# A change to a kernel

A Trainium2 kernel in Tile for eight cores. Each change is traced through the code before it is run; then its result is given, and at the end why.

## The inputs

From the reference program:

~~~python
kernel_name = 'mk_adaln_d1_jaxref_r4_c55e5d'
_drawn_inputs = setup_float32
def setup_float32(seed: int=0):
    np.random.seed(seed)
    _w = jnp.asarray
    def _L0_attn_setup():
        import jax, jax.numpy as jnp
        import numpy as np
        B, T = (4, 512)
        D_MODEL = 256
        N_HEADS = 8
        HEAD_DIM = 64
        KV_LRANK = 64
        def _orthogonalize_per_head(w):
            chunks = w.reshape(N_HEADS, HEAD_DIM, D_MODEL)
            def ns(m):
                A = m @ m.T
                Bm = 1.5 * jnp.eye(HEAD_DIM, dtype=m.dtype) - 0.5 * A
                return Bm @ m
            return jax.vmap(ns)(chunks).reshape(w.shape)
        key = jax.random.key(0)
        ks = jax.random.split(key, 6)
        def lin(k, out_dim, in_dim):
            bound = 1.0 / np.sqrt(in_dim)
            return jax.random.uniform(k, (out_dim, in_dim), jnp.float32, -bound, bound)
        Wq = _orthogonalize_per_head(lin(ks[0], N_HEADS * HEAD_DIM, D_MODEL))
        return {'x': jax.random.normal(ks[1], (B, T, D_MODEL), jnp.float32), 'Wq': Wq, 'Wkv_down': lin(ks[2], KV_LRANK, D_MODEL), 'Wk_up': lin(ks[3], N_HEADS * HEAD_DIM, KV_LRANK), 'Wv_up': lin(ks[4], N_HEADS * HEAD_DIM, KV_LRANK), 'Wo': lin(ks[5], D_MODEL, N_HEADS * HEAD_DIM)}
    _L0_attn_in = _L0_attn_setup()
    def _L0_ffn_setup():
        import jax, jax.numpy as jnp
        import numpy as np
        R = 64
        key = jax.random.key(0)
        k1, k2, k3 = jax.random.split(key, 3)
        B, S, D_IN, D_OUT = (8, 1024, 256, 256)
        x = jax.random.normal(k1, (B, S, D_IN), dtype=jnp.float32)
        weight = jax.random.normal(k2, (D_OUT, D_IN), dtype=jnp.float32) * (1.0 / np.sqrt(D_IN))
        disha = jax.random.normal(k3, (R, D_OUT), dtype=jnp.float32) * 0.01
        return {'x': x, 'weight': weight, 'disha': disha}
    _L0_ffn_in = _L0_ffn_setup()
    _L0_c = _w((lambda *s: np.random.randn(*s).astype(np.float32) * 0.05)(16, 256))
    _L0_wmod = _w((lambda *s: np.random.randn(*s).astype(np.float32) * 0.05)(256, 6 * 256) * 256 ** (-0.5))
    _d = {'L0_attn_x': _L0_attn_in['x'], 'L0_attn_Wq': _L0_attn_in['Wq'], 'L0_attn_Wkv_down': _L0_attn_in['Wkv_down'], 'L0_attn_Wk_up': _L0_attn_in['Wk_up'], 'L0_attn_Wv_up': _L0_attn_in['Wv_up'], 'L0_attn_Wo': _L0_attn_in['Wo'], 'L0_ffn_weight': _L0_ffn_in['weight'], 'L0_ffn_disha': _L0_ffn_in['disha'], 'L0_c': _L0_c, 'L0_wmod': _L0_wmod}
    _x0 = _d['L0_attn_x']
    _d['L0_attn_x'] = jax.random.normal(jax.random.fold_in(jax.random.key(0), 1), (16, 1024, 256), dtype=_x0.dtype)
    del _x0
    return _d
def setup_float32(seed=0):
    import zlib
    import numpy as np
    out = dict(_drawn_inputs(seed))
    spreads = {}
    factors = {'L0_attn_Wq': 8.0,
     'L0_attn_Wkv_down': 8.0,
     'L0_attn_Wk_up': 8.0,
     'L0_attn_Wv_up': 8.0,
     'L0_attn_Wo': 8.0,
     'L0_ffn_weight': 5.997,
     'L0_ffn_disha': 37.496}
    for name, (base, spread) in spreads.items():
        noise = np.random.default_rng([zlib.crc32(name.encode()), seed]).standard_normal(out[name].shape)
        drawn = base * np.exp(spread * noise) if base else spread * noise
        out[name] = jnp.asarray(drawn.astype(out[name].dtype))
    for name, factor in factors.items():
        out[name] = (out[name] * factor).astype(out[name].dtype)
    return out
def setup_inputs():
    return {k: jnp.asarray(v).astype(jnp.bfloat16) for k, v in setup_float32(0).items()}
~~~

## The kernel

This version passes the check below.

~~~python
import concourse.tile as tile
from concourse import bass, mybir
from concourse.libnrt import (
    PhysicalAddress,
    get_dma_mask_from_physical,
    logical_to_physical_core_id,
)
from concourse.masks import make_identity
F32 = mybir.dt.float32
F16 = mybir.dt.float16
BF = mybir.dt.bfloat16
ACT = mybir.ActivationFunctionType
ALU = mybir.AluOpType
AX = mybir.AxisListType
ENG = mybir.EngineType
N_B = 2
EPS = 1e-5
def input_shard_spec():
    eight = ("core_a", "core_b", "hbm")
    return {
        "L0_attn_x": (eight, None, None),
        "L0_c": (eight, None),
    }
def kernel(tc, ins, outs):
    nc = tc.nc
    x = ins["L0_attn_x"]
    out = outs[0]
    with (
        tc.sbuf_pool(name="const", bufs=1) as const,
        tc.sbuf_pool(name="work", bufs=2) as work,
        tc.psum_pool(name="mx", bufs=2) as mxp,
        tc.psum_pool(name="sp", bufs=1) as sp,
        tc.psum_pool(name="acc", bufs=2) as accp,
    ):
        _body(tc, nc, ins, x, out, const, work, mxp, sp, accp)
def _body(tc, nc, ins, x, out, const, work, mxp, sp, accp):
    V, S, G, T = nc.vector, nc.scalar, nc.gpsimd, nc.tensor
    def ring():
        return mxp.tile([128, 2, 512], F32, tag="mx", name="mx")
    def acc(shape, dt=F32):
        return accp.tile(shape, dt, tag="acc", name="acc")
    warm = const.tile([128, 512], F16, name="warm")
    V.memset(warm[:], 0.0)
    def keep_warm(n, cols=512):
        t = ring()
        for _ in range(n):
            T.matmul(
                t[:, 0, 0:cols], lhsT=warm[:, 0:128], rhs=warm[:, 0:cols],
                start=True, stop=True,
            )
    xs = [const.tile([128, 4, 256], BF, name=f"x_{f}") for f in range(4)]
    def load_x(f):
        b, qh = divmod(f, 2)
        nc.sync.dma_start(
            xs[f][:],
            x[b, qh * 512 : (qh + 1) * 512, :].rearrange("(p t) d -> p t d", t=4),
        )
    cT = const.tile([128, 2, N_B], BF, name="cT")
    with nc.allow_non_contiguous_dma(reason="512 values of c, transposed"):
        for b in range(N_B):
            nc.scalar.dma_start(
                cT[:, :, b], ins["L0_c"][b, :].rearrange("(k p) -> p k", p=128)
            )
    S.preload_act_table_set("natural_log_exp_and_others")
    load_x(0)
    load_x(1)
    wd = const.tile([64, 256], BF, name="wd")
    nc.sync.dma_start(wd[:], ins["L0_attn_Wkv_down"][:, :])
    wmod = const.tile([128, 2, 1536], BF, name="wmod")
    wmod_v = ins["L0_wmod"].rearrange("(k p) n -> p k n", p=128)
    nc.sync.dma_start(wmod[:, :, 0:512], wmod_v[:, :, 0:512])
    wq = const.tile([128, 4, 256], BF, name="wq")
    nc.sync.dma_start(wq[:], ins["L0_attn_Wq"].rearrange("(k p) n -> p k n", p=128))
    wk = const.tile([128, 4, 64], BF, name="wk")
    nc.sync.dma_start(wk[:], ins["L0_attn_Wk_up"].rearrange("(k p) n -> p k n", p=128))
    load_x(2)
    load_x(3)
    nc.sync.dma_start(wmod[:, :, 512:1536], wmod_v[:, :, 512:1536])
    wo = const.tile([128, 2, 512], BF, name="wo")
    nc.sync.dma_start(wo[:], ins["L0_attn_Wo"].rearrange("(k p) n -> p k n", p=128))
    wv = const.tile([128, 4, 64], BF, name="wv")
    nc.sync.dma_start(wv[:], ins["L0_attn_Wv_up"].rearrange("(k p) n -> p k n", p=128))
    wf = const.tile([128, 2, 256], BF, name="wf")
    nc.sync.dma_start(wf[:], ins["L0_ffn_weight"].rearrange("(k p) n -> p k n", p=128))
    dish = const.tile([128, 256], BF, name="dish")
    for i in range(2):
        nc.sync.dma_start(dish[i * 64 : (i + 1) * 64, :], ins["L0_ffn_disha"][:, :])
    idf = const.tile([128, 128], F32, name="idf")
    make_identity(nc, idf[:])
    id16 = const.tile([128, 128], F16, name="id16")
    G.tensor_copy(id16[:], idf[:])
    idb = const.tile([128, 128], BF, name="idb")
    G.tensor_copy(idb[:], idf[:])
    ones = const.tile([128, 128], F16, name="ones")
    G.memset(ones[:], 0.0)
    G.memset(ones[0:1, :], 16.0)
    G.memset(ones[64:65, :], 16.0)
    N_M = 2
    mrow = []
    m16 = []
    for i in range(N_M):
        t = const.tile([128, 512], F16, name=f"mrow{i}")
        G.memset(t[:], 0.0)
        mrow.append(t)
        t = const.tile([128, 32], F16, name=f"m16_{i}")
        G.memset(t[:], 0.0)
        m16.append(t)
    def stats(src, mv, k):
        st = work.tile([128, 6], F32, tag="bnst", name="bnst", bufs=4)
        V.bn_stats(st[:], src)
        V.bn_aggr(mv[:, k, :], st[:])
    def rstd_of(mv, rs, ks):
        ln = work.tile([128, 8], F32, tag="lnv", name="lnv")
        S.activation(ln[:, ks], mv[:, ks, 1], ACT.Ln, bias=eps_t[:, 0:1])
        S.activation(rs[:, ks], ln[:, ks], ACT.Exp, scale=-0.5)
    eps_t = const.tile([128, 1], F32, name="eps_t")
    V.memset(eps_t[:], EPS)
    xn = [None, None]
    lnst = {}
    def ln1_stats(b, half):
        if half == 0:
            mv = work.tile([128, 8, 2], F32, tag="mv1", name="mv1")
            rs = work.tile([128, 8], F32, tag="rs1", name="rs1")
            nb = work.tile([128, 8], F32, tag="nb1", name="nb1")
            lnst[b] = mv, rs, nb
            xn[b] = work.tile([128, 8, 256], F16, tag="xn", name="xn", bufs=1)
        mv, rs, nb = lnst[b]
        for k in range(half * 4, half * 4 + 4):
            stats(xs[b * 2 + half][:, k % 4, :], mv, k)
        ks = slice(half * 4, half * 4 + 4)
        rstd_of(mv, rs, ks)
        V.scalar_tensor_tensor(
            nb[:, ks], mv[:, ks, 0], -1.0, rs[:, ks], ALU.mult, ALU.mult
        )
    def ln1_norm(b, half, on_act):
        mv, rs, nb = lnst[b]
        for i in range(4):
            k = half * 4 + i
            src = xs[b * 2 + half][:, i, :]
            if i in on_act:
                S.activation(
                    xn[b][:, k, :], src, ACT.Identity,
                    scale=rs[:, k : k + 1], bias=nb[:, k : k + 1],
                )
            else:
                V.tensor_scalar(
                    xn[b][:, k, :], src, mv[:, k, 0:1], rs[:, k : k + 1],
                    ALU.subtract, ALU.mult,
                )
    sil = const.tile([128, 2, N_B], F32, name="sil")
    sil_b = const.tile([128, 3, 2, N_B], BF, name="sil_b")
    modT = const.tile([128, 4, 2, N_B], F32, name="modT")
    gate = const.tile([128, 2, N_B, 256], F32, name="gate")
    def silu_c():
        cf = work.tile([128, 2, N_B], F32, tag="cf", name="cf", bufs=1)
        V.tensor_copy(cf[:], cT[:])
        e = work.tile([128, 2, N_B], F32, tag="ce", name="ce", bufs=1)
        V.tensor_scalar_max(e[:], cf[:], -80.0)
        S.activation(e[:], e[:], ACT.Exp, scale=-1.0)
        V.tensor_scalar_add(e[:], e[:], 1.0)
        V.reciprocal(e[:], e[:])
        V.tensor_mul(sil[:], cf[:], e[:])
        rem = work.tile([128, 2, N_B], F32, tag="crem", name="crem", bufs=1)
        V.tensor_copy(sil_b[:, 0], sil[:])
        V.tensor_sub(rem[:], sil[:], sil_b[:, 0])
        V.tensor_copy(sil_b[:, 1], rem[:])
        V.tensor_sub(rem[:], rem[:], sil_b[:, 1])
        V.tensor_copy(sil_b[:, 2], rem[:])
        G.tensor_copy(rep[:], sil_b[:].unsqueeze(4).to_broadcast([128, 3, 2, N_B, 128]))
    rep = work.tile([128, 3, 2, N_B, 128], BF, tag="x1b", name="silrep", bufs=1)
    def modulation_T(js):
        ps = acc([128, 2, 2, N_B])
        for i, j in enumerate(js):
            blk = (0, 1, 3, 4)[j]
            for c in range(2):
                n = 0
                for k in range(2):
                    for s in range(2):
                        T.matmul(
                            ps[:, i, c, :],
                            lhsT=wmod[:, k, blk * 256 + c * 128 : blk * 256 + (c + 1) * 128],
                            rhs=sil_b[:, s, k, :],
                            start=n == 0, stop=n == 3,
                        )
                        n += 1
        for i, j in enumerate(js):
            V.tensor_scalar_add(modT[:, j], ps[:, i], float(j % 2))
    scratch = []
    def gates(b, j):
        ps = acc([128, 256])
        blk = (2, 5)[j]
        n = 0
        for k in range(2):
            for s in range(3):
                T.matmul(
                    ps[:], lhsT=rep[:, s, k, b, :],
                    rhs=wmod[:, k, blk * 256 : (blk + 1) * 256],
                    start=n == 0, stop=n == 5,
                )
                n += 1
        if not scratch:
            scratch.append(work.tile([128, 4, 256], F32, tag="xn", name="scr", bufs=1))
        g = scratch[0][:, j, :]
        S.copy(g, ps[:])
        pos = work.tile([128, 256], F32, tag="oT", name="gpos")
        neg = work.tile([128, 256], F32, tag="oT", name="gneg")
        G.tensor_scalar_max(pos[:], g, 0.25)
        G.tensor_scalar_min(neg[:], g, -0.25)
        G.tensor_scalar(g, g, 0.0, None, ALU.is_ge)
        G.tensor_sub(pos[:], pos[:], neg[:])
        G.tensor_mul(pos[:], pos[:], g)
        G.tensor_add(gate[:, j, b, :], pos[:], neg[:])
    wdT = const.tile([128, 2, 128], F16, name="wdT")
    A = const.tile([128, 2, 4, 2, 64], F16, name="A")
    Bg = [const.tile([128, 4, 256], F16, name=f"Bg{b}") for b in range(N_B)]
    sbrow = [const.tile([128, 256], F32, name=f"sbrow{b}") for b in range(N_B)]
    avg = const.tile([128, 128], F16, name="avg")
    G.memset(avg[:], 1.0 / 256.0)
    W2g = [const.tile([128, 2, 256], F16, name=f"W2g{b}") for b in range(N_B)]
    def weights_q():
        ps = acc([128, 2, 64], BF)
        for k in range(2):
            T.transpose(ps[:, k, :], wd[:, k * 128 : (k + 1) * 128], idb[0:64, 0:64])
        for i in range(2):
            S.copy(wdT[:, :, i * 64 : (i + 1) * 64], ps[:])
        pa = ring()
        for h in range(2):
            for c in range(2):
                for p in range(4):
                    T.matmul(
                        pa[:, h, c * 256 + p * 64 : c * 256 + (p + 1) * 64],
                        lhsT=wq[h * 64 : (h + 1) * 64, p, c * 128 : (c + 1) * 128],
                        rhs=wk[h * 64 : (h + 1) * 64, p, :],
                        start=True, stop=True,
                    )
        for h in range(2):
            S.mul(
                A[:, :, :, h, :],
                pa[:, h, :].rearrange("d (c p r) -> d c p r", c=2, p=4),
                0.125,
            )
    woT = const.tile([128, 4, 256], BF, name="woT")
    W2 = const.tile([128, 2, 256], F32, name="W2")
    Bw = {}
    def w_oT(half):
        ps = acc([128, 2, 256], BF)
        for j in range(2):
            for o in range(2):
                T.transpose(
                    ps[:, j, o * 128 : (o + 1) * 128],
                    wo[:, o, (half * 2 + j) * 128 : (half * 2 + j + 1) * 128],
                    idb[:],
                )
        S.copy(woT[:, half * 2 : half * 2 + 2, :], ps[:])
    def w_2():
        ps = acc([128, 2, 256], BF)
        for c in range(2):
            for o in range(2):
                T.transpose(
                    ps[:, c, o * 128 : (o + 1) * 128],
                    wf[:, o, c * 128 : (c + 1) * 128], idb[:],
                )
        S.copy(W2[:], ps[:])
        G.tensor_tensor(
            W2[:], W2[:], dish[:].unsqueeze(1).to_broadcast([128, 2, 256]), ALU.add
        )
    def w_B(half):
        if half == 0:
            Bw[0] = const.tile([128, 4, 256], F16, name="Bw")
        pb = acc([128, 2, 256])
        for j in range(2):
            p = half * 2 + j
            for h in range(2):
                hs = slice(h * 64, (h + 1) * 64)
                T.matmul(
                    pb[hs, j, :],
                    lhsT=wv[hs, p, :], rhs=woT[hs, p, :], start=True, stop=True,
                )
        S.copy(Bw[0][:, half * 2 : half * 2 + 2, :], pb[:])
    def w_Bg(b):
        for half in range(2):
            hs = slice(half * 2, half * 2 + 2)
            G.tensor_tensor(
                Bg[b][:, hs], Bw[0][:, hs],
                gate[:, 0, b, :].unsqueeze(1).to_broadcast([128, 2, 256]), ALU.mult,
            )
    wg_ = {}
    def w_f0(b):
        wg = work.tile([128, 2, 256], F32, tag="x1h", name="wg", bufs=1)
        wg_[b] = wg
        G.tensor_tensor(
            wg[:], W2[:],
            gate[:, 1, b, :].unsqueeze(1).to_broadcast([128, 2, 256]), ALU.mult,
        )
        w16 = work.tile([128, 2, 256], F16, tag="w16", name="w16", bufs=1)
        G.tensor_copy(w16[:], wg[:])
        rep2 = work.tile([128, 2, 128], F16, tag="sbrep", name="sbrep", bufs=1)
        G.tensor_copy(rep2[:], modT[:, 2, :, b].unsqueeze(2).to_broadcast([128, 2, 128]))
        for c in range(2):
            G.tensor_scalar(
                wg[:, c, :], wg[:, c, :], modT[:, 3, c, b : b + 1], None, ALU.mult
            )
        w16c = work.tile([128, 2, 256], F16, tag="w16c", name="w16c", bufs=1)
        G.tensor_copy(w16c[:], wg[:])
        wg_[b] = wg, w16, rep2, w16c
    def w_f1(b):
        wg, w16, rep2, w16c = wg_[b]
        ps = acc([128, 2, 256])
        for c in range(2):
            T.matmul(
                ps[:, 0, :], lhsT=rep2[:, c, :], rhs=w16[:, c, :],
                start=c == 0, stop=c == 1,
            )
        for c in range(2):
            T.matmul(
                ps[:, 1, :], lhsT=avg[:], rhs=w16c[:, c, :], start=c == 0, stop=c == 1
            )
        S.copy(sbrow[b][:], ps[:, 0, :])
        cm = scratch[0][:, 2, :]
        S.copy(cm, ps[:, 1, :])
        G.tensor_tensor(
            W2g[b][:], wg[:], cm.unsqueeze(1).to_broadcast([128, 2, 256]), ALU.subtract
        )
    hT, latd, lat16, latn = {}, {}, {}, {}
    def prep_hT(b, half):
        if half == 0:
            hT[b] = work.tile([128, 2, 1024], F16, tag="hT", name="hT")
        ps = acc([128, 2, 512], F16)
        for c in range(2):
            for k in range(4):
                T.transpose(
                    ps[:, c, k * 128 : (k + 1) * 128],
                    xn[b][:, half * 4 + k, c * 128 : (c + 1) * 128], id16[:],
                )
        for c in range(2):
            o = hT[b][:, c, half * 512 : (half + 1) * 512]
            if c == 0:
                V.tensor_scalar(
                    o, ps[:, c], modT[:, 1, c, b : b + 1], modT[:, 0, c, b : b + 1],
                    ALU.mult, ALU.add,
                )
            else:
                S.activation(
                    o, ps[:, c], ACT.Identity,
                    scale=modT[:, 1, c, b : b + 1], bias=modT[:, 0, c, b : b + 1],
                )
    lf = {}
    def prep_lat(b, th):
        if th == 0:
            lat16[b] = work.tile([128, 1024], F16, tag="lat16", name="lat16")
            lf[b] = work.tile([128, 1024], F32, tag="x1", name="lf")
        sl = slice(th * 512, (th + 1) * 512)
        ps = acc([128, 512])
        for c in range(2):
            T.matmul(
                ps[:], lhsT=wdT[:, c, :], rhs=hT[b][:, c, sl], start=c == 0, stop=c == 1
            )
        if b == 0:
            V.tensor_scalar_mul(lat16[b][:, sl], ps[:], 1.0 / 16.0)
        else:
            S.mul(lat16[b][:, sl], ps[:], 1.0 / 16.0)
        S.copy(lf[b][:, sl], ps[:])
    def prep_diff(b):
        d = work.tile([128, 1024], F16, tag="latd", name="latd")
        latd[b] = d
        eff = work.tile([128, 128], F32, tag="eff", name="eff", bufs=1)
        for c in range(8):
            sl = slice(c * 128, (c + 1) * 128)
            if c == 0:
                G.tensor_copy(d[:, sl], lf[b][:, sl])
                G.tensor_copy(eff[:], d[:, sl])
                continue
            G.tensor_sub(d[:, sl], lf[b][:, sl], eff[:])
            if c < 7:
                G.tensor_add(eff[:], eff[:], d[:, sl])
    def prep_latn(b):
        ln = work.tile([128, 8, 65], F16, tag="latn", name="latn")
        latn[b] = ln
        ps = acc([128, 8, 64])
        for k in range(8):
            for c in range(2):
                T.matmul(
                    ps[:, k, :], lhsT=hT[b][:, c, k * 128 : (k + 1) * 128],
                    rhs=wdT[:, c, 0:64], start=c == 0, stop=c == 1,
                )
        G.memset(ln[:, :, 64:65], 1.0)
        S.copy(ln[:, :, 0:64], ps[:])
    units = [(b, qh, p) for b in range(N_B) for qh in range(2) for p in range(4)]
    NU = len(units)
    qT, mp, P, O = {}, {}, {}, {}
    On = {}
    mt = {}
    HS = (slice(0, 64), slice(64, 128))
    def is_half(u):
        return u >= NU - 4
    def half_of(u):
        k = u - (NU - 4)
        return (k % 2) * 2, (k // 2) * 2
    def on_view(u, h):
        b, qh, p = units[u]
        o = On[(b, qh)]
        if is_half(u):
            p0, t0 = half_of(u)
            return o[:, t0 : t0 + 2, p0 * 2 : p0 * 2 + 4, :].rearrange(
                "q t (i h) r -> q h i t r", h=2
            )[:, h]
        return o[:, :, p * 2 + h, :]
    def o_view(u, o):
        if is_half(u):
            return o.rearrange("q (i t) r -> q i t r", i=2)
        return o
    def rc_view(u, r):
        if is_half(u):
            return r.rearrange("q (i t) -> q i t", i=2).unsqueeze(3).to_broadcast(
                [128, 2, 2, 64]
            )
        return r.unsqueeze(2).to_broadcast([128, 4, 64])
    def q_proj(u):
        b, qh, p = units[u]
        ps = acc([128, 512])
        parts = [(p, 0, 512)]
        if is_half(u):
            p0, t0 = half_of(u)
            parts = [(p0, t0 * 128, 256), (p0 + 1, t0 * 128, 256)]
        for i, (pp, q0, n) in enumerate(parts):
            for c in range(2):
                T.matmul(
                    ps[:, i * n : (i + 1) * n],
                    lhsT=A[:, c, pp, :, :].rearrange("d h r -> d (h r)"),
                    rhs=hT[b][:, c, qh * 512 + q0 : qh * 512 + q0 + n],
                    start=c == 0, stop=c == 1,
                )
        q = work.tile([128, 512], F16, tag="qT", name="qT", bufs=8)
        S.copy(q[:], ps[:])
        qT[u] = q
    def max_mm(u, i, h):
        b, qh, p = units[u]
        t, kh = i // 2, i % 2
        if (u, i) not in mt:
            mt[(u, i)] = mxp.tile([128, 2, 512], F32, tag="mx", name="mx")
        T.matmul(
            mt[(u, i)][:, h, :], lhsT=qT[u][HS[h], t * 128 : (t + 1) * 128],
            rhs=lat16[b][HS[h], kh * 512 : (kh + 1) * 512], start=True, stop=True,
        )
    def max_red(u, i):
        t, kh = i // 2, i % 2
        if i == 0:
            mp[u] = work.tile([128, 2, 2, 4], F32, tag="mp", name="mp", bufs=3)
        V.tensor_reduce(mp[u][:, kh, :, t], mt.pop((u, i))[:], AX.X, ALU.max, negate=True)
    def max_out(u):
        m = m16[u % N_M]
        V.tensor_tensor(
            m[:].rearrange("p (t e) -> p e t", e=8)[:, 0:2],
            mp[u][:, 0], mp[u][:, 1], ALU.min,
        )
    def max_rows(u):
        m = m16[u % N_M]
        mT = work.tile([128, 32], F16, tag="mT", name="mT", bufs=3)
        V.transpose(mT[:], m[:])
        for h in range(2):
            nc.sync.dma_start(
                mrow[u % N_M][h * 64 : h * 64 + 1, :].rearrange(
                    "o (n i) -> o n i", n=16
                ),
                mT[:].rearrange("(n e) i -> e n i", e=8)[h],
            )
    def m_add(u, h):
        T.matmul(
            sbank[h][:], lhsT=ones[HS[h], :], rhs=mrow[u % N_M][HS[h], :],
            start=True, stop=False, skip_group_check=True,
        )
    sbank = [sp.tile([128, 512], F32, name=f"sbank{h}") for h in range(2)]
    def st_mm(u, c, h):
        b, qh, p = units[u]
        hs = HS[h]
        if c == 0:
            if h == 0:
                P[u] = work.tile([128, 8, 2, 512], F16, tag="P", name="P", bufs=2)
        T.matmul(
            sbank[h][:].rearrange("k (b t i) -> k b t i", b=4, t=4),
            lhsT=latd[b][hs, c * 128 : (c + 1) * 128],
            rhs=qT[u][hs, :].rearrange("r (t b i) -> r b t i", t=4, b=4),
            start=False, stop=True, skip_group_check=True,
        )
    def st_exp(u, c, h):
        S.activation(
            P[u][:, c, h, :].rearrange("k (t b i) -> k b t i", t=4, b=4),
            sbank[h][:].rearrange("k (b t i) -> k b t i", b=4, t=4), ACT.Exp,
        )
    def p_tile(u, ks, c, h, t):
        return P[u][ks, c, h, t * 128 : (t + 1) * 128]
    def av_mm(u, half, ts):
        b, qh, p = units[u]
        if half == 0 and 0 in ts:
            O[u] = [acc([128, 4, 65]) for h in range(2)]
        for t in ts:
            for c in range(8):
                for h in (half, 1 - half):
                    ks = HS[h ^ half]
                    T.matmul(
                        O[u][h][:, t, :], lhsT=p_tile(u, ks, c, h, t),
                        rhs=latn[b][ks, c, :],
                        start=half == 0 and c == 0 and t == 0,
                        stop=half == 1 and c == 7, skip_group_check=True,
                    )
    O_last = []
    def warm_o(n):
        for _ in range(n):
            T.matmul(
                O_last[0][:, 0, 260:512], lhsT=warm[:, 0:128], rhs=warm[:, 0:252],
                start=False, stop=True, skip_group_check=True,
            )
    def av_stream(u, cs):
        b, qh, p = units[u]
        if 0 in cs:
            t = ring()
            O_last.append(t)
            O[u] = [t[:, h, 0:260].rearrange("q (t r) -> q t r", t=4) for h in range(2)]
        for c in cs:
            for h in range(2):
                for t in range(4):
                    T.matmul(
                        O[u][h][:, t, :], lhsT=p_tile(u, slice(0, 128), c, h, t),
                        rhs=latn[b][:, c, :],
                        start=c == 0 and t == 0, stop=c == 7, skip_group_check=True,
                    )
    of_ = {}
    def o_copy(u, h):
        if h == 0:
            of_[u] = work.tile([128, 2, 4, 65], F32, tag="of", name="of")
        S.copy(of_[u][:, h], O[u][h][:])
    def o_norm(u):
        b, qh, p = units[u]
        if p == 0:
            On[(b, qh)] = work.tile([128, 4, 8, 64], F16, tag="On", name="On")
        rc = work.tile([128, 2, 4], F32, tag="rc", name="rc")
        V.reciprocal(rc[:], of_[u][:, :, :, 64])
        for h in range(2):
            G.tensor_tensor(
                on_view(u, h), o_view(u, of_[u][:, h, :, 0:64]), rc_view(u, rc[:, h]),
                ALU.mult,
            )
    def o_direct(u):
        b, qh, p = units[u]
        rc = work.tile([128, 2, 4], F32, tag="rc", name="rc")
        for h in range(2):
            V.reciprocal(rc[:, h], O[u][h][:, :, 64])
        for h in range(2):
            V.tensor_tensor(
                on_view(u, h), o_view(u, O[u][h][:, :, 0:64]), rc_view(u, rc[:, h]),
                ALU.mult,
            )
    def o_last(u):
        b, qh, p = units[u]
        p0, t0 = half_of(u)
        v = O_last[0][:, :, 0:260].rearrange("q h (i t r) -> q t i h r", i=2, t=2)
        rc = work.tile([128, 2, 2, 2], F32, tag="rc", name="rc")
        for tt in range(2):
            V.reciprocal(rc[:, tt], v[:, tt, :, :, 64])
        for tt in range(2):
            V.tensor_tensor(
                On[(b, qh)][:, t0 + tt, p0 * 2 : p0 * 2 + 4, :].rearrange(
                    "q (i h) r -> q i h r", i=2
                ),
                v[:, tt, :, :, 0:64],
                rc[:, tt].unsqueeze(3).to_broadcast([128, 2, 2, 64]), ALU.mult,
            )
    outsb = {}
    gbuf = [const.tile([128, 7, 4, 256], BF, name=f"gbuf{f}") for f in range(4)]
    oT, x1, x1h, x1b, x1T, mv2, rs2 = {}, {}, {}, {}, {}, {}, {}
    def ph_tr(f, tt, on_dve=False):
        b, qh = divmod(f, 2)
        ps = acc([128, 2, 4, 128], F16)
        for j in range(2):
            for p in range(4):
                T.transpose(
                    ps[:, j, p, :],
                    On[(b, qh)][:, tt * 2 + j, p * 2 : p * 2 + 2, :].rearrange(
                        "q h r -> q (h r)"
                    ),
                    id16[:],
                )
        oT[(f, tt)] = work.tile([128, 2, 4, 128], F16, tag="oT", name="oT")
        if on_dve:
            V.tensor_copy(oT[(f, tt)][:], ps[:])
            return
        S.copy(oT[(f, tt)][:, 0], ps[:, 0])
        after.append(lambda: S.copy(oT[(f, tt)][:, 1], ps[:, 1]))
    after = []
    def ph_op(f, t, ps=None, later=False):
        b, qh = divmod(f, 2)
        if t == 0:
            x1h[f] = work.tile([128, 4, 256], F16, tag="x1h", name="x1h", bufs=1)
            x1b[f] = work.tile([128, 4, 256], F32, tag="x1b", name="x1b", bufs=1)
            mv2[f] = work.tile([128, 8, 2], F32, tag="mv2", name="mv2")
            rs2[f] = work.tile([128, 8], F32, tag="rs2", name="rs2")
        po = acc([128, 256])[:] if ps is None else ps
        if not later:
            T.matmul(po, lhsT=idb[:], rhs=xs[f][:, t, :], start=True, stop=False)
        for p in range(4):
            T.matmul(
                po, lhsT=oT[(f, t // 2)][:, t % 2, p, :], rhs=Bg[b][:, p, :],
                start=later and p == 0, stop=p == 3,
            )
        if not later:
            S.copy(x1h[f][:, t, :], po)
            G.tensor_tensor(x1b[f][:, t, :], x1h[f][:, t, :], sbrow[b][:], ALU.add)
    def ph_add(f, t, po):
        b = f // 2
        V.tensor_tensor(x1h[f][:, t, :], po, xs[f][:, t, :], ALU.add)
        G.tensor_tensor(x1b[f][:, t, :], x1h[f][:, t, :], sbrow[b][:], ALU.add)
    def ph_op2(f, ts):
        r = ring()
        for j, t in enumerate(ts):
            ph_op(f, t, r[:, j, 0:256], True)
        for j, t in enumerate(ts):
            ph_add(f, t, r[:, j, 0:256])
    def ph_xt2(f, ts):
        r = ring()
        n = len(ts)
        ps = r[:, 0, :].bitcast(F16).rearrange("q (c i) -> q c i", c=2)[:, :, 0 : n * 128]
        if f not in x1T:
            x1T[f] = work.tile([128, 2, 512], F16, tag="x1T", name="x1T", bufs=1)
        for c in range(2):
            for i, t in enumerate(ts):
                T.transpose(
                    ps[:, c, i * 128 : (i + 1) * 128],
                    x1h[f][:, t, c * 128 : (c + 1) * 128], id16[:],
                )
        V.tensor_copy(x1T[f][:, :, ts[0] * 128 : (ts[-1] + 1) * 128], ps)
    def ph_ff2(f, ts):
        r = ring()
        b = f // 2
        if f not in outsb:
            outsb[f] = (
                xs[0] if f == 3
                else work.tile([128, 4, 256], BF, tag="ob", name="ob", bufs=3)
            )
        for i, t in enumerate(ts):
            pf = r[:, i // 2, (i % 2) * 256 : (i % 2 + 1) * 256]
            for c in range(2):
                T.matmul(
                    pf, lhsT=x1T[f][:, c, t * 128 : (t + 1) * 128],
                    rhs=W2g[b][:, c, :], start=c == 0, stop=c == 1,
                )
        for i, t in enumerate(ts):
            pf = r[:, i // 2, (i % 2) * 256 : (i % 2 + 1) * 256]
            V.scalar_tensor_tensor(
                outsb[f][:, t, :], pf, rs2[f][:, t : t + 1], x1b[f][:, t, :],
                ALU.mult, ALU.add,
            )
    def ph_st(f, ts):
        for t in ts:
            st = work.tile([128, 6], F32, tag="bnst", name="bnst", bufs=4)
            V.bn_stats(st[:], x1h[f][:, t, :])
            st_[(f, t)] = st
        for t in ts:
            V.bn_aggr(mv2[f][:, t, :], st_[(f, t)][:])
    st_ = {}
    def ph_rs(f, tts):
        rstd_of(mv2[f], rs2[f], slice(tts[0] * 2, tts[-1] * 2 + 2))
    def ph_xt(f, tts=(0, 1)):
        n = len(tts)
        ps = acc([128, 2, n * 256], F16)
        for c in range(2):
            for i in range(2 * n):
                T.transpose(
                    ps[:, c, i * 128 : (i + 1) * 128],
                    x1h[f][:, tts[0] * 2 + i, c * 128 : (c + 1) * 128], id16[:],
                )
        if f not in x1T:
            x1T[f] = work.tile([128, 2, 512], F16, tag="x1T", name="x1T", bufs=1)
        cs = slice(tts[0] * 256, tts[0] * 256 + n * 256)
        if n == 1:
            S.copy(x1T[f][:, :, cs], ps[:])
            return
        S.copy(x1T[f][:, 0, cs], ps[:, 0])
        after.append(lambda: S.copy(x1T[f][:, 1, cs], ps[:, 1]))
    def ph_ff(f, tt):
        b, qh = divmod(f, 2)
        if tt == 0:
            outsb[f] = work.tile([128, 4, 256], BF, tag="ob", name="ob", bufs=3)
        pf = acc([128, 2, 256])
        for j in range(2):
            t = tt * 2 + j
            for c in range(2):
                T.matmul(
                    pf[:, j, :], lhsT=x1T[f][:, c, t * 128 : (t + 1) * 128],
                    rhs=W2g[b][:, c, :], start=c == 0, stop=c == 1,
                )
        for j in range(2):
            t = tt * 2 + j
            V.scalar_tensor_tensor(
                outsb[f][:, t, :], pf[:, j, :], rs2[f][:, t : t + 1], x1b[f][:, t, :],
                ALU.mult, ALU.add,
            )
    L = {}
    def lp_tr():
        ps = acc([128, 2, 2, 128], F16)
        for j in range(2):
            for p in range(2):
                T.transpose(
                    ps[:, j, p, :],
                    On[(1, 1)][:, 2 + j, p * 2 : p * 2 + 2, :].rearrange(
                        "q h r -> q (h r)"
                    ),
                    id16[:],
                )
        oT[(3, 1)] = work.tile([128, 2, 4, 128], F16, tag="oT", name="oT")
        V.tensor_copy(oT[(3, 1)][:, :, 0:2, :], ps[:])
    def lp_op(t, p):
        T.matmul(
            L["po"][:, t % 2, 0:256], lhsT=oT[(3, 1)][:, t % 2, p, :],
            rhs=Bg[1][:, p, :], start=False, stop=p == 3, skip_group_check=True,
        )
    def lp_x():
        L["po"] = ring()
        for t in (2, 3):
            T.matmul(
                L["po"][:, t % 2, 0:256], lhsT=idb[:], rhs=xs[3][:, t, :],
                start=True, stop=False, skip_group_check=True,
            )
    def lp_ops():
        for t in (2, 3):
            for p in range(2):
                lp_op(t, p)
    def last_phase(cc):
        f, b, qh = 3, 1, 1
        po = L["po"]
        def tr(t):
            ps = acc([128, 2, 128], F16)
            for i in range(2):
                T.transpose(
                    ps[:, i, :],
                    On[(b, qh)][:, t, 4 + i * 2 : 6 + i * 2, :].rearrange(
                        "q h r -> q (h r)"
                    ),
                    id16[:],
                )
            (S.copy if t == 3 else V.tensor_copy)(oT[(3, 1)][:, t % 2, 2:4, :], ps[:])
        def x1(t):
            S.copy(x1h[f][:, t, :], po[:, t % 2, 0:256])
            G.tensor_tensor(x1b[f][:, t, :], x1h[f][:, t, :], sbrow[b][:], ALU.add)
        def xt(t):
            ps = sbank[t % 2][:].bitcast(F16)[:, 0:256].rearrange("q (c i) -> q c i", c=2)
            for c in range(2):
                T.transpose(ps[:, c, :], x1h[f][:, t, c * 128 : (c + 1) * 128], id16[:])
            S.copy(x1T[f][:, :, t * 128 : (t + 1) * 128], ps)
        def ff(t):
            pf = acc([128, 256])
            for c in range(2):
                T.matmul(
                    pf[:], lhsT=x1T[f][:, c, t * 128 : (t + 1) * 128],
                    rhs=W2g[b][:, c, :], start=c == 0, stop=c == 1,
                )
            V.scalar_tensor_tensor(
                outsb[f][:, t, :], pf[:], rs2[f][:, t : t + 1],
                x1b[f][:, t, :], ALU.mult, ALU.add,
            )
        tr(2)
        tr(3)
        for t in (2, 3):
            for p in (2, 3):
                lp_op(t, p)
        keep_warm(1, 512)
        x1(2)
        x1(3)
        ph_st(3, (2, 3))
        xt(2)
        rstd_of(mv2[f], rs2[f], slice(2, 4))
        xt(3)
        ff(2)
        exchange(cc, 5, (4,))
        ff(3)
        exchange(cc, 6, (5, 6))
    pieces = [(0, 0, 4), (1, 0, 4), (2, 0, 2), (2, 2, 2), (3, 0, 2), (3, 2, 1), (3, 3, 1)]
    def exchange(cc, send_i, store_is, part=None):
        def logical(arm, r):
            return logical_to_physical_core_id(
                arm.logical - arm.logical % 8 + r,
                arm.node_id_4 if hasattr(arm, "node_id_4") else 0,
                trn_type="TRN2",
            )
        for arm in tc.SwitchCoreId([ENG.Pool, ENG.SP], n=128):
            me = arm.logical % 8
            if me and send_i is not None:
                f, t0, nt = pieces[send_i]
                dst = logical(arm, 0)
                pa = PhysicalAddress.from_phys(dst, node_id=arm.pa.node_id)
                cc.remote_dma(
                    gbuf[f][:, me - 1, t0 : t0 + nt], outsb[f][:, t0 : t0 + nt],
                    remote_sem=cc.sems[send_i], local_sem=cc.sems[len(pieces)], pid=pa.pnc, routing_id=pa.rid,
                    dma_engine_mask=get_dma_mask_from_physical(arm.pa.phys, dst),
                )
                if send_i == len(pieces) - 1:
                    n = bin(get_dma_mask_from_physical(arm.pa.phys, dst)).count("1")
                    cc.wait_inc(
                        cc.sems[len(pieces)], n * len(pieces),
                        acquire_for_writing=[outsb[i][:] for i in range(4)],
                        block_collective=True,
                    )
            if not me:
                if send_i == 0:
                    cc.wait_entry_barrier(synchronizes=[gbuf[0][:]])
                for i in store_is:
                    f, t0, nt = pieces[i]
                    ts = slice(t0, t0 + nt)
                    view = out.rearrange("(r b) (q p t) d -> b q p r t d", b=N_B, q=2, t=4)[
                        f // 2, f % 2
                    ]
                    total = 0
                    for k in range(1, 8):
                        mask = get_dma_mask_from_physical(logical(arm, k), arm.pa.phys)
                        total += bin(mask).count("1")
                    if part == 0:
                        nc.sync.dma_start(view[:, 0, ts], outsb[f][:, ts])
                    if part != 1:
                        cc.wait_inc(cc.sems[i], total, acquire=[gbuf[f][:, :, ts]])
                    lo, hi = (0, 7) if part is None else ((0, 3), (3, 7))[part]
                    if part is None:
                        nc.sync.dma_start(view[:, 0, ts], outsb[f][:, ts])
                    nc.sync.dma_start(
                        view[:, 1 + lo : 1 + hi, ts].rearrange("p r t d -> p r (t d)"),
                        gbuf[f][:, lo:hi, ts].rearrange("p r t d -> p r (t d)"),
                    )
    LAG = 13
    misc = {}
    def at(g, f, *args):
        misc.setdefault(g, []).append((f, args))
    def slot(u, c):
        return LAG + 8 * u + c
    with tc.collective(
        replica_groups=[list(range(8))], shared_outs=[g[:] for g in gbuf],
        sems=len(pieces) + 1,
    ) as cc:
        keep_warm(14)
        silu_c()
        ln1_stats(0, 0)
        ln1_norm(0, 0, (0, 1, 2, 3))
        ln1_stats(0, 1)
        modulation_T((0, 1))
        prep_hT(0, 0)
        ln1_norm(0, 1, (3,))
        weights_q()
        prep_hT(0, 1)
        for th in range(2):
            prep_lat(0, th)
        q_proj(0)
        prep_diff(0)
        ln1_stats(1, 0)
        ln1_stats(1, 1)
        at(0, q_proj, 1)
        at(1, ln1_norm, 1, 0, (0, 1, 2, 3))
        at(1, prep_latn, 0)
        at(2, ln1_norm, 1, 1, (0, 1, 2, 3))
        at(2, q_proj, 2)
        at(3, prep_hT, 1, 0)
        at(4, prep_hT, 1, 1)
        at(5, prep_lat, 1, 0)
        at(6, prep_lat, 1, 1)
        at(6, prep_diff, 1)
        at(7, prep_latn, 1)
        for u in range(3, 8):
            at(5 + u, q_proj, u)
        at(slot(0, 5), gates, 0, 0)
        at(slot(0, 6), gates, 0, 1)
        at(slot(0, 7), w_oT, 0)
        at(slot(1, 5), w_oT, 1)
        at(slot(1, 6), w_2)
        at(slot(1, 7), modulation_T, (2, 3))
        at(slot(2, 5), w_B, 0)
        at(slot(2, 6), w_B, 1)
        at(slot(2, 6), w_Bg, 0)
        at(slot(2, 7), gates, 1, 0)
        at(slot(2, 7), w_f0, 0)
        at(slot(3, 5), gates, 1, 1)
        at(slot(3, 6), w_f1, 0)
        at(slot(3, 6), w_Bg, 1)
        at(slot(3, 7), w_f0, 1)
        at(slot(4, 7), w_f1, 1)
        for u, u0, c0 in zip(
            range(8, NU), (4, 4, 6, 8, 8, 8, 11, 12), (5, 6, 7, 5, 6, 7, 7, 6)
        ):
            at(slot(u0, c0), q_proj, u)
        for f, v, ops, ff in (
            (0, 5, ((5, 7), (6, 5), (6, 6), (6, 6)), ((7, 6), (7, 7))),
            (1, 9, ((9, 7), (10, 5), (10, 6), (10, 7)), ((11, 6), (12, 5))),
        ):
            at(slot(v, 5), ph_tr, f, 0)
            at(slot(v, 6), ph_tr, f, 1)
            for t in range(4):
                at(slot(*ops[t]), ph_op, f, t)
                at(slot(*ops[t]) + 1 + (ops[t] == ops[t - 1]), ph_st, f, (t,))
            at(slot(v + 2, 2), ph_rs, f, (0, 1))
            at(slot(v + 2, 5), ph_xt, f)
            at(slot(*ff[0]), ph_ff, f, 0)
            at(slot(*ff[1]), ph_ff, f, 1)
            at(slot(*ff[1]), exchange, cc, f, ())
            at(slot(v + 5, 0), exchange, cc, None, (f,), 0)
            at(slot(v + 6, 0), exchange, cc, None, (f,), 1)
        at(slot(13, 5), ph_tr, 2, 0)
        at(slot(13, 6), ph_tr, 2, 1)
        at(slot(13, 7), ph_op, 2, 0)
        at(slot(14, 0), ph_st, 2, (0,))
        at(slot(14, 3), ph_op2, 2, (1, 2))
        at(slot(14, 3), ph_st, 2, (1, 2))
        at(slot(14, 4), ph_op2, 2, (3,))
        at(slot(14, 4), ph_st, 2, (3,))
        at(slot(14, 5), ph_xt2, 2, (0, 1, 2, 3))
        at(slot(14, 5), ph_rs, 2, (0, 1))
        at(slot(14, 6), ph_ff2, 2, (0, 1))
        at(slot(14, 6), exchange, cc, 2, ())
        at(slot(14, 6), ph_tr, 3, 0, True)
        at(slot(14, 7), ph_ff2, 2, (2, 3))
        at(slot(14, 7), exchange, cc, 3, ())
        at(slot(15, 0), ph_op2, 3, (0, 1))
        at(slot(15, 0), ph_st, 3, (0, 1))
        at(slot(15, 1), ph_xt2, 3, (0, 1))
        at(slot(15, 2), ph_rs, 3, (0,))
        at(slot(15, 5), ph_ff2, 3, (0, 1))
        at(slot(15, 5), exchange, cc, 4, (2, 3))
        at(slot(15, 6), lp_tr)
        at(slot(15, 6), lp_x)
        at(slot(15, 7), lp_ops)
        with tc.manual_schedule(engines={ENG.PE, ENG.Activation, ENG.DVE, ENG.SP}):
            for g in range(LAG + NU * 8):
                m = divmod(g, 8) if g < NU * 8 else None
                st = divmod(g - LAG, 8) if g >= LAG else None
                u, c = st or (0, 0)
                if u and c in (1, 2):
                    av_mm(u - 1, 0, (c * 2 - 2, c * 2 - 1))
                if st and c == 0:
                    m_add(u, 0)
                    if m:
                        max_mm(*m, 1)
                    st_mm(u, c, 0)
                    m_add(u, 1)
                    st_exp(u, c, 0)
                    if m:
                        max_mm(*m, 0)
                    st_mm(u, c, 1)
                else:
                    if st:
                        st_mm(u, c, 0)
                    if m:
                        max_mm(*m, 1)
                    if st:
                        st_exp(u, c, 0)
                        st_mm(u, c, 1)
                    if m:
                        max_mm(*m, 0)
                if m:
                    max_red(*m)
                    if m[1] == 0 and m[0]:
                        max_out(m[0] - 1)
                    if m[1] == 1 and m[0]:
                        max_rows(m[0] - 1)
                    if g == NU * 8 - 1:
                        max_out(NU - 1)
                        max_rows(NU - 1)
                if st:
                    st_exp(u, c, 1)
                if u and c in (3, 4):
                    av_mm(u - 1, 1, (c * 2 - 6, c * 2 - 5))
                    if c == 4 and u < NU - 2:
                        o_copy(u - 1, 0)
                    if c == 4 and u >= NU - 2:
                        o_direct(u - 1)
                if u and c == 5 and u < NU - 2:
                    o_copy(u - 1, 1)
                if u and c == 6 and u < NU - 2:
                    o_norm(u - 1)
                if u == NU - 1 and c:
                    av_stream(u, (c - 1,))
                    if c > 5:
                        warm_o(1)
                todo = after[:]
                del after[:]
                for f in todo:
                    f()
                for f, args in misc.get(g, ()):
                    f(*args)
            av_stream(NU - 1, (7,))
            o_last(NU - 1)
            last_phase(cc)
~~~

## The check

Each version is built for the chip and then run in the instruction-level simulator with its race detector on. The run must end, and the outputs must be finite and agree with the reference within bounds. A version can fail by a data race, a semaphore race, a deadlock, NaN or inf, wrong values, a read of memory that it has not written, or a refusal by the build. The simulator fills memory that was never written with NaN and refuses most reads of bytes that still belong to an earlier tile. Tile gives a tile its slot at its first write; tiles of one tag take their slots in the order in which the code first writes them, while other ready work may be reordered; a deadlock over slots is found when the kernel is built. The race detector takes semaphore waits and drains, with what follows from them, as order. Queue order serves between TensorE's matmuls and transposes, except in the row-tile case below; on another engine it does not order a compute instruction's write after an earlier compute instruction's read, whatever the distance. It also counts as data races, when nothing orders them, two engines on one PSUM bank and 32-partition quadrant, reads included; two matmuls from different row tiles of one tiling mode into one bank and quadrant; and two Pool instructions in which different Q7 cores both read or both write the same 16 partitions, the cores being counted from each operand's start partition. A wait on an engine's compute instruction covers its earlier compute instructions. Most reads of SBUF or PSUM bytes last written under another tensor's name are refused, padding included.

## Change 1, to the kernel above

~~~diff
--- before.py
+++ after.py
@@ -198,6 +198,8 @@
                     start=n == 0, stop=n == 5,
                 )
                 n += 1
+                if n % 2 == 0:
+                    yield
         if not scratch:
             scratch.append(work.tile([128, 4, 256], F32, tag="xn", name="scr", bufs=1))
         g = scratch[0][:, j, :]
@@ -251,6 +253,7 @@
                     wo[:, o, (half * 2 + j) * 128 : (half * 2 + j + 1) * 128],
                     idb[:],
                 )
+        yield
         S.copy(woT[:, half * 2 : half * 2 + 2, :], ps[:])
     def w_2():
         ps = acc([128, 2, 256], BF)
@@ -260,6 +263,7 @@
                     ps[:, c, o * 128 : (o + 1) * 128],
                     wf[:, o, c * 128 : (c + 1) * 128], idb[:],
                 )
+        yield
         S.copy(W2[:], ps[:])
         G.tensor_tensor(
             W2[:], W2[:], dish[:].unsqueeze(1).to_broadcast([128, 2, 256]), ALU.add
@@ -276,6 +280,7 @@
                     pb[hs, j, :],
                     lhsT=wv[hs, p, :], rhs=woT[hs, p, :], start=True, stop=True,
                 )
+            yield
         S.copy(Bw[0][:, half * 2 : half * 2 + 2, :], pb[:])
     def w_Bg(b):
         for half in range(2):
@@ -311,10 +316,12 @@
                 ps[:, 0, :], lhsT=rep2[:, c, :], rhs=w16[:, c, :],
                 start=c == 0, stop=c == 1,
             )
+        yield
         for c in range(2):
             T.matmul(
                 ps[:, 1, :], lhsT=avg[:], rhs=w16c[:, c, :], start=c == 0, stop=c == 1
             )
+        yield
         S.copy(sbrow[b][:], ps[:, 0, :])
         cm = scratch[0][:, 2, :]
         S.copy(cm, ps[:, 1, :])
@@ -430,6 +437,8 @@
                     rhs=hT[b][:, c, qh * 512 + q0 : qh * 512 + q0 + n],
                     start=c == 0, stop=c == 1,
                 )
+                if n == 512 or c:
+                    yield
         q = work.tile([128, 512], F16, tag="qT", name="qT", bufs=8)
         S.copy(q[:], ps[:])
         qT[u] = q
@@ -580,20 +589,41 @@
                     ),
                     id16[:],
                 )
+            yield
         oT[(f, tt)] = work.tile([128, 2, 4, 128], F16, tag="oT", name="oT")
         if on_dve:
             V.tensor_copy(oT[(f, tt)][:], ps[:])
             return
         S.copy(oT[(f, tt)][:, 0], ps[:, 0])
-        after.append(lambda: S.copy(oT[(f, tt)][:, 1], ps[:, 1]))
+        yield
+        S.copy(oT[(f, tt)][:, 1], ps[:, 1])
     after = []
-    def ph_op(f, t, ps=None, later=False):
-        b, qh = divmod(f, 2)
-        if t == 0:
+    def ph_op1(f, t):
+        ph_alloc(f)
+        b = f // 2
+        po = acc([128, 256])
+        T.matmul(po[:], lhsT=idb[:], rhs=xs[f][:, t, :], start=True, stop=False)
+        for p in range(4):
+            T.matmul(
+                po[:], lhsT=oT[(f, t // 2)][:, t % 2, p, :], rhs=Bg[b][:, p, :],
+                start=False, stop=p == 3,
+            )
+            if p % 2:
+                yield
+        S.copy(x1h[f][:, t, :], po[:])
+        G.tensor_tensor(x1b[f][:, t, :], x1h[f][:, t, :], sbrow[b][:], ALU.add)
+        yield
+        yield
+        ph_st(f, (t,))
+    def ph_alloc(f):
+        if f not in x1h:
             x1h[f] = work.tile([128, 4, 256], F16, tag="x1h", name="x1h", bufs=1)
             x1b[f] = work.tile([128, 4, 256], F32, tag="x1b", name="x1b", bufs=1)
             mv2[f] = work.tile([128, 8, 2], F32, tag="mv2", name="mv2")
             rs2[f] = work.tile([128, 8], F32, tag="rs2", name="rs2")
+    def ph_op(f, t, ps=None, later=False):
+        b, qh = divmod(f, 2)
+        ph_alloc(f)
         po = acc([128, 256])[:] if ps is None else ps
         if not later:
             T.matmul(po, lhsT=idb[:], rhs=xs[f][:, t, :], start=True, stop=False)
@@ -668,6 +698,7 @@
                     ps[:, c, i * 128 : (i + 1) * 128],
                     x1h[f][:, tts[0] * 2 + i, c * 128 : (c + 1) * 128], id16[:],
                 )
+            yield
         if f not in x1T:
             x1T[f] = work.tile([128, 2, 512], F16, tag="x1T", name="x1T", bufs=1)
         cs = slice(tts[0] * 256, tts[0] * 256 + n * 256)
@@ -675,7 +706,8 @@
             S.copy(x1T[f][:, :, cs], ps[:])
             return
         S.copy(x1T[f][:, 0, cs], ps[:, 0])
-        after.append(lambda: S.copy(x1T[f][:, 1, cs], ps[:, 1]))
+        yield
+        S.copy(x1T[f][:, 1, cs], ps[:, 1])
     def ph_ff(f, tt):
         b, qh = divmod(f, 2)
         if tt == 0:
@@ -688,6 +720,7 @@
                     pf[:, j, :], lhsT=x1T[f][:, c, t * 128 : (t + 1) * 128],
                     rhs=W2g[b][:, c, :], start=c == 0, stop=c == 1,
                 )
+            yield
         for j in range(2):
             t = tt * 2 + j
             V.scalar_tensor_tensor(
@@ -827,12 +860,34 @@
     misc = {}
     def at(g, f, *args):
         misc.setdefault(g, []).append((f, args))
+    queue = []
+    def point():
+        todo = after[:]
+        del after[:]
+        for f in todo:
+            f()
+        while queue:
+            try:
+                next(queue[0])
+                return
+            except StopIteration:
+                queue.pop(0)
+    def flush():
+        while queue or after:
+            point()
+    def run(gen):
+        for _ in gen:
+            pass
     def slot(u, c):
         return LAG + 8 * u + c
     with tc.collective(
         replica_groups=[list(range(8))], shared_outs=[g[:] for g in gbuf],
         sems=len(pieces) + 1,
     ) as cc:
+        def later(f, *args):
+            gen = f(*args)
+            if gen is not None:
+                yield from gen
         keep_warm(14)
         silu_c()
         ln1_stats(0, 0)
@@ -845,7 +900,7 @@
         prep_hT(0, 1)
         for th in range(2):
             prep_lat(0, th)
-        q_proj(0)
+        run(q_proj(0))
         prep_diff(0)
         ln1_stats(1, 0)
         ln1_stats(1, 1)
@@ -889,8 +944,7 @@
             at(slot(v, 5), ph_tr, f, 0)
             at(slot(v, 6), ph_tr, f, 1)
             for t in range(4):
-                at(slot(*ops[t]), ph_op, f, t)
-                at(slot(*ops[t]) + 1 + (ops[t] == ops[t - 1]), ph_st, f, (t,))
+                at(slot(*ops[t]), ph_op1, f, t)
             at(slot(v + 2, 2), ph_rs, f, (0, 1))
             at(slot(v + 2, 5), ph_xt, f)
             at(slot(*ff[0]), ph_ff, f, 0)
@@ -900,8 +954,7 @@
             at(slot(v + 6, 0), exchange, cc, None, (f,), 1)
         at(slot(13, 5), ph_tr, 2, 0)
         at(slot(13, 6), ph_tr, 2, 1)
-        at(slot(13, 7), ph_op, 2, 0)
-        at(slot(14, 0), ph_st, 2, (0,))
+        at(slot(13, 7), ph_op1, 2, 0)
         at(slot(14, 3), ph_op2, 2, (1, 2))
         at(slot(14, 3), ph_st, 2, (1, 2))
         at(slot(14, 4), ph_op2, 2, (3,))
@@ -936,6 +989,7 @@
                     st_mm(u, c, 0)
                     m_add(u, 1)
                     st_exp(u, c, 0)
+                    point()
                     if m:
                         max_mm(*m, 0)
                     st_mm(u, c, 1)
@@ -946,6 +1000,7 @@
                         max_mm(*m, 1)
                     if st:
                         st_exp(u, c, 0)
+                        point()
                         st_mm(u, c, 1)
                     if m:
                         max_mm(*m, 0)
@@ -974,12 +1029,16 @@
                     av_stream(u, (c - 1,))
                     if c > 5:
                         warm_o(1)
-                todo = after[:]
-                del after[:]
-                for f in todo:
-                    f()
                 for f, args in misc.get(g, ()):
-                    f(*args)
+                    if g < LAG or f is ph_rs or (f is exchange and args[1] is None):
+                        gen = f(*args)
+                        if gen is not None:
+                            queue.append(gen)
+                    else:
+                        queue.append(later(f, *args))
+                point()
+                if g < LAG or c == 0 or u >= NU - 2:
+                    flush()
             av_stream(NU - 1, (7,))
             o_last(NU - 1)
             last_phase(cc)
~~~

### Trace

1. Hunks in order.
- `gates`, `w_oT`, `w_2`, `w_B`, `w_f1`, `q_proj`, `ph_tr`, `ph_xt`, `ph_ff` gain `yield`. Each becomes a generator holding one `acc` bank across its pauses.
- `ph_tr` and `ph_xt` copy their second half after a `yield` instead of through `after`.
- `ph_op1` (`acc`, `x1h`, `x1b`) ends with `ph_st`. `ph_alloc` replaces the `t == 0` allocation.
- `queue`, `point`, `flush`, `run`, `later` are added, and `q_proj(0)` goes through `run`.
- Separate `ph_st` entries for f = 0, 1 and for tile 0 of f = 2 are removed.
- The main loop gains a `point()` after `st_exp(u, c, 0)`, a dispatch rule, and a flush.

2. Does every generator get driven? `q_proj(0)` is exhausted by `run`. Every other printed caller of a generator is an `at` entry. For `g < LAG` the entry is called: a plain function runs at once and a generator joins `queue`. Later entries are wrapped by `later`, whose `yield from gen` drives either kind. `point` pops on `StopIteration` and moves to the next job; `flush` loops until both lists are empty. The last misc entries sit at u = 15, where `u >= NU - 2` flushes every step, so nothing remains at `last_phase`. No body is skipped.

3. Can the delay break a reader issued directly? First trips: `q_proj(1)` at g = 0 is flushed in that step because `g < LAG`, and `max_mm` for unit 1 starts at g = 8. `q_proj(3..7)` at g = 8..12 are flushed there too. Middle: `q_proj(8)` is queued at `slot(4,5)` = 50, finished by the flush at `slot(5,0)` = 53, needed at 64. `q_proj(10)` at 68 is flushed at 69, needed at 80. Units 11, 12 and 13 (82 to 84) are flushed at 85, needed from 88. Last: unit 14 at 108, flushed at 109, needed at 112; unit 15 at 115, flushed at 117, needed at 120. Every `qT[u]` exists under its name in time.

4. The main suspicion is a slot cycle on `acc` (bufs=2). `av_mm(u-1, 0, ...)` at c = 1 writes both `O` tiles and holds them until `o_copy` at c = 4 and c = 5. Would a paused or new job need a third bank between? The flush at every c == 0 empties the queue before c = 1. The only misc entry at c in 1..4 for u up to 13 is `ph_rs` at (v+2, 2), called directly and using no `acc`. At c = 5 `o_copy(u - 1, 1)` is emitted before the misc loop. At u = 14 and 15 the entries at c 1..4 use `ring()` and `o_direct` releases `O` at c = 4; (14,6) `ph_tr` and (15,6) `lp_tr` come later. Only the queue head is open, so one bank is held across a pause and the other is free. No cycle arises.

5. Worked queue at u = 5. `ph_tr(0,0)` joins at (5,5): that end point transposes j = 0, (5,6) mid transposes j = 1, (5,6) end copies half 0. At (5,7) mid half 1 is copied, the job ends, and the same `point` starts `ph_tr(0,1)` in the other bank. `ph_op1(0,0)` joins at (5,7) and the flush at the end of (6,0) completes all. `oT` (two slots): its next tile is written by `ph_tr(1,0)` at u = 9, after the last `ph_op1` of f = 0, flushed at (7,0).

6. Is an accumulation damaged by work between its matmuls? `q_proj` pauses between c = 0 (`start`) and c = 1, with `st_mm` and `max_mm` between. Those write `sbank` and `mx`, and the `acc` job has its own bank. The Trainium skill's PSUM page says that `first_mm` clears bits over the written bank and quadrants only, so the other bank's bits survive. `gates` (pauses after n = 2, 4, 6) and `ph_op1` (after p = 1, 3) stand alike. In `w_f1` the `ps[:, 0]` group has ended before `ps[:, 1]` starts; the bits cleared are not needed again.

7. Row tiles: `w_B` pairs `wv[hs]` with `pb[hs]`, so rows 0..63 write quadrants 0 and 1, rows 64..127 quadrants 2 and 3. Each quadrant keeps one row tile, for j = 0 and j = 1. The new neighbours `st_mm(u, c, 1)` and `max_mm` use other banks, so no shared bank × quadrant appears.

8. Could `point()`, which lies after `max_mm(*m, 1)` has opened an `mx` tile, call `ring()`? Ring jobs start at `slot(14,3)` = 128, where `m` is None. From u = 14 each step ends flushed, so from (14,1) on the mid point is empty.

9. Single-slot tags. `x1h`: `wg` of b = 1 is last read by `w_f1(1)`, flushed at (5,0), before `ph_op1(0,0)`. `x1h[0]` is last read by `ph_xt` at (7,5), flushed at (8,0), before f = 1 at (9,7). `x1h[1]` is done by u = 12, before f = 2. `x1b[0]` and `x1b[1]` end with `ph_ff`, flushed at (8,0) and (13,0). `rep` ends with `gates(1,1)`, flushed at (4,0). `ph_alloc` allocates once per f, including f = 3 through `ph_op2`.

10. Does `ph_rs` run before the statistics exist? For f = 0 the last `ph_op1` joins at (6,6), and its trailing `ph_st` is out by the flush at (7,0); `ph_rs` is at (7,2). For f = 1: queued (10,7), flushed (11,0), read (11,2). For f = 2 all statistics precede `ph_rs` in (14,5). `mv2` is written first each time.

11. Exchanges: `exchange(cc, f, ())` stays behind `ph_ff(f, 1)` in the queue, so `outsb` is complete. Sends leave by (8,0) and (13,0); the core-0 waits stay at (10,0), (11,0), (14,0), (15,0). Semaphores and counts are untouched, and the entry barrier still comes first.

12. ACT order: each queued `S.copy` reads matmuls already emitted on PE. No PE instruction waits for an ACT instruction that itself sits behind it in a circle.

13. The riskiest new access is a paused job's `acc` tile against the two `O` tiles. `if g < LAG or c == 0 or u >= NU - 2: flush()` closes it. No fault was found in data order, banks, slots or semaphores, so a pass is forecast.

Verdict before the run: it passes the check (chance of passing: 90 in 100).

### Result

The version passed the check.

## Why change 1 passed

A near version read memory that it had not written, or went out of bounds:

~~~text
concourse.bass_interp.WorkerFailure: Worker process crashed during simulation: 1 (exit code 1), 2 (exit code 1), 3 (exit code 1), 4 (exit code 1), 5 (exit code 1), 6 (exit code 1), 7 (exit code 1), 8 (exit code 1)
Worker 1 raised RuntimeError: Attempt to read data for sbuf tensor Bw_1141 (id: 121) accessed memory that's uninitialized
(The other workers' errors are in this exception's `raised`, and on stderr.)
~~~

From that version to this one:

~~~diff
--- before.py
+++ after.py
@@ -596,5 +596,6 @@
             return
         S.copy(oT[(f, tt)][:, 0], ps[:, 0])
-        after.append(lambda: S.copy(oT[(f, tt)][:, 1], ps[:, 1]))
+        yield
+        S.copy(oT[(f, tt)][:, 1], ps[:, 1])
     after = []
     def ph_op1(f, t):
@@ -706,5 +707,6 @@
             return
         S.copy(x1T[f][:, 0, cs], ps[:, 0])
-        after.append(lambda: S.copy(x1T[f][:, 1, cs], ps[:, 1]))
+        yield
+        S.copy(x1T[f][:, 1, cs], ps[:, 1])
     def ph_ff(f, tt):
         b, qh = divmod(f, 2)
@@ -884,6 +886,7 @@
     ) as cc:
         def later(f, *args):
-            f(*args)
-            yield
+            gen = f(*args)
+            if gen is not None:
+                yield from gen
         keep_warm(14)
         silu_c()
@@ -947,5 +950,5 @@
             at(slot(*ff[0]), ph_ff, f, 0)
             at(slot(*ff[1]), ph_ff, f, 1)
-            at(slot(*ff[1]), later, exchange, cc, f, ())
+            at(slot(*ff[1]), exchange, cc, f, ())
             at(slot(v + 5, 0), exchange, cc, None, (f,), 0)
             at(slot(v + 6, 0), exchange, cc, None, (f,), 1)
@@ -1028,7 +1031,10 @@
                         warm_o(1)
                 for f, args in misc.get(g, ()):
-                    gen = f(*args)
-                    if gen is not None:
-                        queue.append(gen)
+                    if g < LAG or f is ph_rs or (f is exchange and args[1] is None):
+                        gen = f(*args)
+                        if gen is not None:
+                            queue.append(gen)
+                    else:
+                        queue.append(later(f, *args))
                 point()
                 if g < LAG or c == 0 or u >= NU - 2:
~~~

The easiest break was a job issued before the queued job that writes its operand. At `slot(2, 6)` the list holds `w_B(1)` and then `w_Bg(0)`. `w_B` is now a generator, while `w_Bg` is plain and reads both halves of `Bw[0]`.

In the near version a plain function ran at once at `gen = f(*args)`. By then the queued `w_B(0)` had only run its matmuls: j = 0 at the end of (2,5), j = 1 at the middle of (2,6). Its `S.copy(Bw[0][:, half * 2 : half * 2 + 2, :], pb[:])` had not been issued and `w_B(1)` had not started, so `w_Bg(0)` read a tile with no earlier write. The message names `Bw` and "uninitialized". It names no instruction, but only `w_Bg` reads `Bw[0]`, and `w_Bg(1)` comes at (3,6), after both copies, so the reader was `w_Bg(0)`.

Here `queue.append(later(f, *args))` puts `w_Bg(0)` behind both. `w_B(0)` copies at the end of (2,6) and `w_B(1)` at the end of (2,7), after which `w_Bg(0)` runs in the same `point`. `yield from gen` makes the wrapper run generators to the end.

The rule is the message's: for most reads, a tile's bytes must be written, under that tile's name, before they are read. The code supplies the order; Tile only orders a read after writes already issued.

On a chip. No chip run of this version is shown, and a pass in the simulator leaves that open.

The trace in hindsight. The forecast was right. Step 2 decided it in part: it shows that every queued job is driven to its end. Its phrase "Later entries are wrapped by `later`" is false for `ph_rs` and for the `exchange` entries whose `send_i` is None, which the misc loop calls directly. Step 2 does not test a plain reader against a queued writer; `w_B` to `w_Bg` appears in no step, although step 7 treats `w_B`'s row tiles. Steps 3, 5, 9 and 10 recount correctly (for example 50, 53, 64 and 115, 117, 120). Step 11 is wrong on the core-0 waits: at (11,0) and (15,0) `part` is 1, which skips `cc.wait_inc` and only stores, so of its four places only (10,0) and (14,0) declare a wait. Step 6 is wrong on `q_proj` for units 12 to 15: there `n` is 256, so it pauses only after c = 1, when the part's group has ended; its conclusion stands.

Step 4 has one false phrase: "the entries at c 1..4 use `ring()`". At (14,3), (14,4) and (15,2) there are also `ph_st` and `ph_rs`, which take neither `ring()` nor `acc`; its conclusion stands. No step rests on left-out lines. The pass settles for the simulator the doubts on `acc` slots, banks and `x1h` reuse.

To carry over. When some helpers become generators drained from a queue, check each plain helper that reads their results: it must join the same queue behind them or otherwise come after they have issued the writes it reads, as behind a flush or `run`, or it is issued before its operand's write.
